# A change to a kernel

A Trainium2 kernel in Tile. Each change is traced through the code before it is run; then its result is given, and at the end why.

## The reference

~~~python
import numpy as np
import jax
import jax.numpy as jnp
def _softmax(x, axis=-1):
    return jax.nn.softmax(x, axis=axis)
def _gelu(x):
    return jax.nn.gelu(x, approximate=True)
def _silu(x):
    return jax.nn.silu(x)
def _sigmoid(x):
    return jax.nn.sigmoid(x)
def _layernorm(x, axis=-1, eps=1e-05):
    m = jnp.mean(x, axis=axis, keepdims=True)
    v = jnp.var(x, axis=axis, keepdims=True)
    return (x - m) / jnp.sqrt(v + eps)
def _scatter_add(tgt, idx, src, axis=0):
    return tgt.at[idx].add(src)
def _segment_sum(src, seg, n):
    return jax.ops.segment_sum(src, seg, n)
kernel_name = 'mk_seq_postln_d1_jaxref_r4_4009cc'
def setup_inputs(seed: int=0):
    np.random.seed(seed)
    _w = jnp.asarray
    def _L0_attn_setup():
        import jax, jax.numpy as jnp
        import numpy as np
        D_MODEL = 256
        NHEAD = 16
        HEAD_DIM = D_MODEL // NHEAD
        B, L = (4, 1024)
        LN_EPS = 1e-05
        def _retention(v, lam):
            def step(state, v_t):
                state = lam[None, :, None] * state + v_t
                return (state, state)
            v_l_first = jnp.swapaxes(v, 0, 1)
            init = jnp.zeros(v_l_first.shape[1:], dtype=v.dtype)
            _, states = jax.lax.scan(step, init, v_l_first)
            return jnp.swapaxes(states, 0, 1)
        key = jax.random.key(seed)
        ks = jax.random.split(key, 8)
        x = jax.random.normal(ks[0], (B, L, D_MODEL), dtype=jnp.float32)
        sin = jnp.zeros((L, HEAD_DIM), dtype=jnp.float32)
        cos = jnp.zeros((L, HEAD_DIM), dtype=jnp.float32)
        decay = jax.random.uniform(ks[1], (NHEAD, 2, 1), dtype=jnp.float32)
        scale = 0.02
        Wq = jax.random.normal(ks[2], (D_MODEL, D_MODEL), dtype=jnp.float32) * scale
        Wv = jax.random.normal(ks[3], (D_MODEL, D_MODEL), dtype=jnp.float32) * scale
        Wo = jax.random.normal(ks[4], (D_MODEL, D_MODEL), dtype=jnp.float32) * scale
        Wg = jax.random.normal(ks[5], (D_MODEL, D_MODEL), dtype=jnp.float32) * scale
        ln_g = jnp.ones((D_MODEL,), dtype=jnp.float32)
        ln_b = jnp.zeros((D_MODEL,), dtype=jnp.float32)
        return {'x': x, 'sin': sin, 'cos': cos, 'decay': decay, 'Wq': Wq, 'Wv': Wv, 'Wo': Wo, 'Wg': Wg, 'ln_g': ln_g, 'ln_b': ln_b}
    _L0_attn_in = _L0_attn_setup()
    def _L0_ffn_setup():
        import jax, jax.numpy as jnp
        import numpy as np
        TOP_K = 2
        N_EXPERTS = 8
        key = jax.random.key(seed)
        k_x, k_g, k_w1, k_w2 = jax.random.split(key, 4)
        B, S, d_in, d_hid, d_out, E = (8, 512, 256, 512, 256, N_EXPERTS)
        s_gate = float(np.sqrt(6.0 / (d_in + E)))
        s_w1 = float(np.sqrt(6.0 / (d_in + d_hid)))
        s_w2 = float(np.sqrt(6.0 / (d_hid + d_out)))
        x = jax.random.normal(k_x, (B, S, d_in), dtype=jnp.float32)
        gate_W = jax.random.uniform(k_g, (d_in, E), jnp.float32, -s_gate, s_gate)
        W1 = jax.random.uniform(k_w1, (E, d_in, d_hid), jnp.float32, -s_w1, s_w1)
        b1 = jnp.zeros((E, d_hid), jnp.float32)
        W2 = jax.random.uniform(k_w2, (E, d_hid, d_out), jnp.float32, -s_w2, s_w2)
        b2 = jnp.zeros((E, d_out), jnp.float32)
        return {'x': x, 'gate_W': gate_W, 'W1': W1, 'b1': b1, 'W2': W2, 'b2': b2}
    _L0_ffn_in = _L0_ffn_setup()
    _d = {'L0_attn_x': _L0_attn_in['x'], 'L0_attn_sin': _L0_attn_in['sin'], 'L0_attn_cos': _L0_attn_in['cos'], 'L0_attn_decay': _L0_attn_in['decay'], 'L0_attn_Wq': _L0_attn_in['Wq'], 'L0_attn_Wv': _L0_attn_in['Wv'], 'L0_attn_Wo': _L0_attn_in['Wo'], 'L0_attn_Wg': _L0_attn_in['Wg'], 'L0_attn_ln_g': _L0_attn_in['ln_g'], 'L0_attn_ln_b': _L0_attn_in['ln_b'], 'L0_ffn_gate_W': _L0_ffn_in['gate_W'], 'L0_ffn_W1': _L0_ffn_in['W1'], 'L0_ffn_b1': _L0_ffn_in['b1'], 'L0_ffn_W2': _L0_ffn_in['W2'], 'L0_ffn_b2': _L0_ffn_in['b2']}
    _x0 = _d['L0_attn_x']
    _d['L0_attn_x'] = jax.random.normal(jax.random.fold_in(jax.random.key(seed), 1), (2, 4096, 256), dtype=_x0.dtype)
    del _x0
    return _d
def reference(L0_attn_x, L0_attn_sin, L0_attn_cos, L0_attn_decay, L0_attn_Wq, L0_attn_Wv, L0_attn_Wo, L0_attn_Wg, L0_attn_ln_g, L0_attn_ln_b, L0_ffn_gate_W, L0_ffn_W1, L0_ffn_b1, L0_ffn_W2, L0_ffn_b2):
    def _L0_attn_ref(x, sin, cos, decay, Wq, Wv, Wo, Wg, ln_g, ln_b):
        import jax, jax.numpy as jnp
        import numpy as np
        D_MODEL = 256
        NHEAD = 16
        HEAD_DIM = D_MODEL // NHEAD
        B, L = (4, 1024)
        LN_EPS = 1e-05
        def _retention(v, lam):
            def step(state, v_t):
                state = lam[None, :, None] * state + v_t
                return (state, state)
            v_l_first = jnp.swapaxes(v, 0, 1)
            init = jnp.zeros(v_l_first.shape[1:], dtype=v.dtype)
            _, states = jax.lax.scan(step, init, v_l_first)
            return jnp.swapaxes(states, 0, 1)
        del sin, cos
        Bx, Lx, D = x.shape
        H = decay.shape[0]
        Dh = D // H
        q = (x @ Wq.T).reshape(Bx, Lx, H, Dh)
        v = (x @ Wv.T).reshape(Bx, Lx, H, Dh)
        lam = decay[:, 1, 0]
        state = _retention(v, lam)
        y = (q * state).reshape(Bx, Lx, D)
        mu = jnp.mean(y, axis=-1, keepdims=True)
        var = jnp.mean(jnp.square(y - mu), axis=-1, keepdims=True)
        y = (y - mu) * jax.lax.rsqrt(var + LN_EPS) * ln_g + ln_b
        gate = jax.nn.silu(x @ Wg.T)
        y = y * gate
        return y @ Wo.T
    def _L0_ffn_ref(x, gate_W, W1, b1, W2, b2):
        import jax, jax.numpy as jnp
        import numpy as np
        TOP_K = 2
        N_EXPERTS = 8
        E = W1.shape[0]
        d_in = x.shape[-1]
        d_out = W2.shape[-1]
        x_flat = x.reshape(-1, d_in)
        logits = x_flat @ gate_W
        gates = jax.nn.softmax(logits, axis=-1)
        tk_g, tk_i = jax.lax.top_k(gates, TOP_K)
        tk_g = tk_g / (jnp.sum(tk_g, axis=-1, keepdims=True) + 1e-08)
        cw = jnp.sum(jax.nn.one_hot(tk_i, E, dtype=x.dtype) * tk_g[..., None], axis=1)
        out = x_flat
        for e in range(E):
            h = jax.nn.relu(x_flat @ W1[e] + b1[e])
            out = out + cw[:, e:e + 1] * (h @ W2[e] + b2[e])
        return out.reshape(x.shape[:-1] + (d_out,))
    x = L0_attn_x
    x = _layernorm(x + _L0_attn_ref(x, L0_attn_sin, L0_attn_cos, L0_attn_decay, L0_attn_Wq, L0_attn_Wv, L0_attn_Wo, L0_attn_Wg, L0_attn_ln_g, L0_attn_ln_b), axis=-1)
    x = _layernorm(x + _L0_ffn_ref(x, L0_ffn_gate_W, L0_ffn_W1, L0_ffn_b1, L0_ffn_W2, L0_ffn_b2), axis=-1)
    return x
_drawn_inputs = setup_inputs
def setup_inputs(seed=0):
    import zlib
    import numpy as np
    out = dict(_drawn_inputs(seed))
    spreads = {'L0_attn_sin': (0.0, 0.1),
     'L0_attn_cos': (0.0, 0.1),
     'L0_attn_ln_g': (1.0, 0.6),
     'L0_attn_ln_b': (0.0, 0.57),
     'L0_ffn_b1': (0.0, 0.268),
     'L0_ffn_b2': (0.0, 0.1)}
    factors = {}
    for name, (base, spread) in spreads.items():
        noise = np.random.default_rng([zlib.crc32(name.encode()), seed]).standard_normal(out[name].shape)
        drawn = base * np.exp(spread * noise) if base else spread * noise
        out[name] = jnp.asarray(drawn.astype(out[name].dtype))
    for name, factor in factors.items():
        out[name] = (out[name] * factor).astype(out[name].dtype)
    return out
~~~

## The kernel

This version passes the check below.

~~~python
from contextlib import ExitStack
import concourse.bass as bass
import concourse.tile as tile
from concourse import mybir
from concourse.bass import ds, ts
from concourse.masks import make_identity
from concourse._compat import with_exitstack
FP = mybir.dt.float32
I32 = mybir.dt.int32
AF = mybir.ActivationFunctionType
ALU = mybir.AluOpType
AX = mybir.AxisListType
P = 128
TB = 512
NT = TB // P
SL = 256
EPS = 1e-5
FEW = 5
FIRST = 3
LAG = 1
ENG = mybir.EngineType
IN_ORDER = {ENG.PE, ENG.DVE, ENG.Activation, ENG.SP}
SYNC = mybir.DependencyInfo(mybir.DependencyClass.Sync, mybir.DependencyReason.DATA)
GROUPS = (13, 3)
@with_exitstack
def kernel_body(
    ctx: ExitStack,
    tc: tile.TileContext,
    x: bass.AP,
    decay: bass.AP,
    wqT: bass.AP,
    wvT: bass.AP,
    wgT: bass.AP,
    woT: bass.AP,
    ln_g: bass.AP,
    ln_b: bass.AP,
    gate_w: bass.AP,
    w1: bass.AP,
    b1: bass.AP,
    w2: bass.AP,
    b2: bass.AP,
    out: bass.AP,
):
    nc = tc.nc
    B, L, D = x.shape
    H = decay.shape[0]
    E, _, F = w1.shape
    NC = D // P
    NF = F // P
    NB = B * L // TB
    BPS = L // TB
    DH = D // H
    assert sum(GROUPS) == NB
    xb = x.rearrange("b (n t p) d -> (b n) p t d", t=NT, p=P)
    ob = out.rearrange("b (n t p) d -> (b n) p t d", t=NT, p=P)
    const = ctx.enter_context(tc.tile_pool(name="const", bufs=1))
    ctx.enter_context(tc.manual_schedule(engines=IN_ORDER))
    work = ctx.enter_context(tc.tile_pool(name="work", bufs=2))
    small = ctx.enter_context(tc.tile_pool(name="small", bufs=2))
    slot = ctx.enter_context(tc.tile_pool(name="slot", bufs=2))
    ROW = D + 8
    KEPT = NC * F + D + NF + 1
    dram = ctx.enter_context(tc.tile_pool(name="dram", bufs=1, space=bass.MemoryType.DRAM))
    ps_a = ctx.enter_context(tc.tile_pool(name="ps_a", bufs=3, space=bass.MemoryType.PSUM))
    ps_y = ctx.enter_context(tc.tile_pool(name="ps_y", bufs=2, space=bass.MemoryType.PSUM))
    ps_s = ctx.enter_context(tc.tile_pool(name="ps_s", bufs=3, space=bass.MemoryType.PSUM))
    lam_col = const.tile([P, NC], FP, tag="lam_col", name="lam_col")
    x_tiles = {}
    WIDE = 5
    wide_done = []
    def wide_tile(name):
        wide_done.append(False)
        t = work.tile([P, NT, D], FP, tag="x", name=name, bufs=WIDE)
        return t, len(wide_done) - 1
    def wide_is_free():
        return wide_done[-WIDE]
    def load_x(i):
        t, k = wide_tile(f"x_{i}")
        nc.sync.dma_start(out=t, in_=xb[i])
        x_tiles[i] = t, k
    def load_square(name, w):
        t = const.tile([P, NC, D], FP, tag=name, name=name)
        nc.sync.dma_start(out=t, in_=w.rearrange("(c p) o -> p c o", p=P))
        return t
    load_x(0)
    lam_row = const.tile([1, H], FP, tag="lam_row", name="lam_row")
    nc.sync.dma_start(out=lam_row, in_=decay[:, 1, :].rearrange("h x -> x h"))
    wv_sb = load_square("wv_sb", wvT)
    wg_sb = load_square("wg_sb", wgT)
    wq_sb = load_square("wq_sb", wqT)
    lng_sb = const.tile([P, NC], FP, tag="lng", name="lng_sb")
    nc.sync.dma_start(out=lng_sb, in_=ln_g)
    lnb_sb = const.tile([P, NC], FP, tag="lnb", name="lnb_sb")
    nc.sync.dma_start(out=lnb_sb, in_=ln_b)
    wo_sb = load_square("wo_sb", woT)
    gw_sb = const.tile([P, NC, E], FP, tag="gw", name="gw_sb")
    nc.sync.dma_start(out=gw_sb, in_=gate_w.rearrange("(c p) e -> p c e", p=P))
    ident = const.tile([P, P], FP, tag="ident", name="ident")
    make_identity(nc, ident)
    ones = const.tile([P, P], FP, tag="ones", name="ones")
    nc.vector.memset(ones, 1.0)
    tri = const.tile([P, P], FP, tag="tri", name="tri")
    nc.gpsimd.memset(tri, 0.0)
    nc.gpsimd.affine_select(
        out=tri, in_=tri, compare_op=ALU.is_gt, fill=-1.0, base=0,
        pattern=[[1, P]], channel_multiplier=-1,
    )
    lam_ch = const.tile([1, H, DH], FP, tag="lam_ch", name="lam_ch")
    nc.vector.tensor_copy(lam_ch, lam_row.unsqueeze(2).broadcast_to([1, H, DH]))
    eps_sb = const.tile([P, 1], FP, tag="eps", name="eps_sb")
    nc.vector.memset(eps_sb, EPS)
    half_neg = const.tile([P, NT, 1], FP, tag="half_neg", name="half_neg")
    nc.vector.memset(half_neg, -0.5)
    rank_sb = const.tile([P, NT, E], FP, tag="rank", name="rank_sb")
    for e in range(E):
        nc.vector.memset(rank_sb[:, :, e : e + 1], float(E - e))
    within = const.tile([P, E, NT + 1], FP, tag="within", name="within")
    nc.vector.memset(within, 1.0)
    nc.vector.memset(within[:, :, 0:1], 0.0)
    takes = []
    for k in range(2):
        takes.append(const.tile([P, E, NT + 1], FP, tag=f"take_{k}", name=f"take_{k}"))
        nc.vector.memset(takes[k][:, :, NT:], 0.0)
    load_x(1)
    load_x(2)
    kept = const.tile([P, E, KEPT], FP, tag="kept", name="kept")
    w2_sb = const.tile([P, E, NF, D], FP, tag="w2_sb", name="w2_sb")
    for e in range(E):
        nc.vector.memset(kept[:, e, KEPT - 1 :], float(E - e))
    def keep(e, after):
        dma = nc.sync.dma_start(
            out=w2_sb[:, e, :, :], in_=w2[e].rearrange("(c p) d -> p c d", p=P)
        )
        if after is not None:
            tc.add_manual_dep(dma.ins, after, SYNC, reason="not all at once")
        at = 0
        for src, n in (
            (w1[e].rearrange("(c p) f -> p c f", p=P), NC),
            (b2[e : e + 1].partition_broadcast(P), 1),
            (b1[:, ts(e, NF)].unsqueeze(1), 1),
        ):
            size = n * src.shape[-1]
            nc.sync.dma_start(
                out=kept[:, e, at : at + size].rearrange("p (c f) -> p c f", c=n), in_=src
            )
            at += size
    MAXS = 21
    m_tab = const.tile([1, MAXS, E], FP, tag="m_tab", name="m_tab")
    nc.gpsimd.iota(m_tab, [[1, MAXS], [0, E]], base=0, channel_multiplier=0,
                   allow_small_or_imprecise_dtypes=True)
    row_tab = const.tile([1, 2, MAXS, E], FP, tag="row_tab", name="row_tab")
    nc.gpsimd.iota(row_tab[:, 1], [[0, MAXS], [1, E]], base=0, channel_multiplier=0,
                   allow_small_or_imprecise_dtypes=True)
    m_rows = const.tile([1, 4, E], FP, tag="m_rows", name="m_rows")
    nc.vector.tensor_scalar_mul(m_rows, m_tab[:, :4, :], float(SL))
    NONE = 2 * TB * max(GROUPS)
    zeros = const.tile([P, 1, D], FP, tag="zeros", name="zeros")
    nc.gpsimd.memset(zeros, 0.0)
    none = const.tile([P, 2 * E - 1, ROW - D], FP, tag="none", name="none")
    nc.gpsimd.iota(none, [[P, 2 * E - 1], [0, ROW - D]], base=NONE, channel_multiplier=1,
                   allow_small_or_imprecise_dtypes=True)
    nc.gpsimd.memset(none[:, :, 1:2], 0.0)
    def put_none(rows, k, n):
        rows = rows.rearrange("(n p) d -> p n d", p=P)
        return (
            nc.gpsimd.dma_start(out=rows[:, :, :D], in_=zeros.broadcast_to([P, n, D])),
            nc.gpsimd.dma_start(out=rows[:, :, D:], in_=none[:, k : k + n, :]),
        )
    no_rows = dram.tile([E * P, ROW], FP, tag="no_rows", name="no_rows")
    number = const.tile([P, NT, ROW - D], FP, tag="number", name="number")
    nc.gpsimd.iota(number, [[2 * P, NT], [0, ROW - D]], base=0, channel_multiplier=2,
                   allow_small_or_imprecise_dtypes=True)
    class Group:
        def __init__(self, k, n_blocks):
            self.k, self.n_blocks = k, n_blocks
            self.full = max(0, 4 * n_blocks - 7)
            self.rest = 8 * n_blocks + 7 - 2 * self.full
            assert self.rest <= MAXS
            self.cap = n_blocks * TB + P
            self.dump = E * self.cap
            rows = self.dump + (E - 1) * P
            self.xs = dram.tile([rows, ROW], FP, tag=f"xs_{k}", name=f"xs_{k}")
            self.ys = dram.tile(
                [NONE + (2 * E - 1) * P, D], FP, tag=f"ys_{k}", name=f"ys_{k}"
            )
            self.first = const.tile([P, E], FP, tag=f"first_{k}", name=f"first_{k}")
            nc.gpsimd.iota(self.first, [[self.cap, E]], base=0, channel_multiplier=0,
                           allow_small_or_imprecise_dtypes=True)
            self.base = self.first
            self.taken = const.tile([1, E], FP, tag=f"taken_{k}", name=f"taken_{k}")
            nc.vector.memset(self.taken, 0.0)
            self.filled = []
            self.stored = []
            self.dumps = const.tile([1, MAXS, 1], FP, tag=f"dumps_{k}", name=f"dumps_{k}")
            nc.vector.tensor_scalar(
                self.dumps, m_tab[:, :, 0:1], float(E - 1 - self.rest), 0.0, ALU.add, ALU.max
            )
            nc.vector.tensor_scalar(
                self.dumps, self.dumps, float(P), float(self.dump), ALU.mult, ALU.add
            )
            self.off = const.tile([1, MAXS, E], FP, tag=f"off_{k}", name=f"off_{k}")
            nc.vector.scalar_tensor_tensor(
                self.off, m_tab, float(P), self.dumps.broadcast_to([1, MAXS, E]),
                ALU.mult, ALU.subtract,
            )
        def put(self, dma, filled=None):
            key = f"xs_{self.k}"
            tc.declare_no_dep(dma.ins, group=key, reason="rows of their own")
            tc.add_to_no_dep_group(key, dma.ins)
            (self.filled if filled is None else filled).append(dma.ins.name)
        def put_none(self, row, e):
            self.put(nc.gpsimd.dma_start(out=self.xs[ds(row, P), :], in_=no_rows[ts(e, P), :]))
        def get(self, dma, writers):
            tc.add_to_no_dep_group(f"xs_{self.k}", dma.ins)
            for name in writers:
                tc.add_manual_dep(dma.ins, name, SYNC, reason="rows written before")
        def store(self, dma):
            key = f"ys_{self.k}"
            tc.declare_no_dep(dma.ins, group=key, reason="rows of their own")
            tc.add_to_no_dep_group(key, dma.ins)
            self.stored.append(dma.ins.name)
    groups = [Group(k, n) for k, n in enumerate(GROUPS)]
    def put_nones(after):
        for dma in put_none(no_rows, 0, E):
            tc.add_manual_dep(dma.ins, after, SYNC, reason="weights come first")
        for gr in groups:
            for dma in put_none(gr.xs[gr.dump :, :], E, E - 1):
                tc.add_manual_dep(dma.ins, after, SYNC, reason="weights come first")
                gr.put(dma)
    place = {}
    for gr in groups:
        for j in range(gr.n_blocks):
            place[len(place)] = (gr, j)
    def rstd_of(var, name, last=False):
        n = var.shape[1]
        r = small.tile([P, n, 1], FP, tag="rstd", name=f"rstd_{name}", bufs=6)
        if last:
            nc.scalar.activation(r, var, AF.Sqrt, bias=eps_sb)
            nc.vector.reciprocal(r, r)
            return r
        nc.vector.tensor_scalar_add(r, var, EPS)
        nc.gpsimd.tensor_tensor(r, r, half_neg[:, :n, :], ALU.pow)
        return r
    def row_stats(src, name):
        mv = small.tile([P, NT, 2], FP, tag="mv", name=f"mv_{name}")
        for t in range(NT):
            st = small.tile([P, 6], FP, tag="bnst", name=f"bnst_{name}_{t}", bufs=4)
            nc.vector.bn_stats(st, src(t))
            nc.vector.bn_aggr(mv[:, t, :], st)
        return mv
    def normalise(dst, src, mv, r, name):
        less = small.tile([P, 2, 1], FP, tag="less2", name=f"less_{name}")
        nc.vector.scalar_tensor_tensor(
            less, mv[:, 2:, 0:1], -1.0, r[:, 2:, :], ALU.mult, ALU.mult
        )
        for t in range(2):
            nc.vector.tensor_scalar(
                dst[:, t, :], src(t), mv[:, t, 0:1], r[:, t, :], ALU.subtract, ALU.mult
            )
        for t in range(2, NT):
            nc.scalar.activation(
                dst[:, t, :], src(t), AF.Identity, bias=less[:, t - 2, :], scale=r[:, t, :]
            )
    def columns_of(src, dst, name):
        for c in range(NC):
            pt = ps_a.tile([P, TB], FP, tag="pa", name=f"pt_{name}_{c}")
            for t in range(NT):
                nc.tensor.transpose(pt[:, ts(t, P)], src[:, t, ts(c, P)], ident)
            nc.scalar.copy(dst[:, c, :], pt)
    def project(w, xT, o, name):
        ps = ps_a.tile([P, TB], FP, tag="pa", name=name)
        for c in range(NC):
            last = nc.tensor.matmul(
                ps, w[:, c, ts(o, P)], xT[:, c, :], start=(c == 0), stop=(c == NC - 1)
            )
        projected[0] = last.ins.name
        return ps
    projected = [None]
    states = {}
    x1s = {}
    slots = []
    def attention(i):
        x_t, x_k = x_tiles.pop(i)
        xT = work.tile([P, NC, TB], FP, tag="xT", name=f"xT_{i}", bufs=1)
        columns_of(x_t, xT, f"x_{i}")
        yield
        state = work.tile([P, NC, TB], FP, tag="state", name=f"state_{i}")
        for o in range(NC):
            v_ps = project(wv_sb, xT, o, f"v_{i}_{o}")
            first = i % BPS == 0
            nc.vector.tensor_tensor_scan(
                state[:, o, :],
                lam_col[:, o : o + 1].broadcast_to([P, TB]),
                v_ps,
                0.0 if first else states[i - 1][:, o, TB - 1 : TB],
                ALU.mult,
                ALU.add,
            )
        states[i] = state
        yield
        gate = work.tile([P, NC, TB], FP, tag="gate", name=f"gate_{i}")
        for o in range(NC):
            g_ps = project(wg_sb, xT, o, f"g_{i}_{o}")
            nc.scalar.activation(gate[:, o, :], g_ps, AF.Tanh, scale=0.5)
            nc.vector.scalar_tensor_tensor(
                gate[:, o, :], gate[:, o, :], 1.0, g_ps, ALU.add, ALU.mult
            )
        yield
        y = work.tile([P, NC, TB], FP, tag="y", name=f"y_{i}", bufs=1)
        for o in range(NC):
            q_ps = project(wq_sb, xT, o, f"q_{i}_{o}")
            nc.vector.tensor_tensor(y[:, o, :], q_ps, state[:, o, :], ALU.mult)
        yield
        yn = work.tile([P, NT, D], FP, tag="y", name=f"yn_{i}", bufs=1)
        yt = []
        for t2 in range(NT // 2):
            pt = ps_y.tile([P, 2, D], FP, tag="py", name=f"yt_{i}_{t2}")
            for u in range(2):
                for c in range(NC):
                    nc.tensor.transpose(
                        pt[:, u, ts(c, P)], y[:, c, ts(2 * t2 + u, P)], ident
                    )
            yt.append(pt)
        mv = row_stats(lambda t: yt[t // 2][:, t % 2, :], f"y{i}")
        r = rstd_of(mv[:, :, 1:2], f"y{i}")
        yield
        normalise(yn, lambda t: yt[t // 2][:, t % 2, :], mv, r, f"y{i}")
        yield
        yg = work.tile([P, NC, TB], FP, tag="yg", name=f"yg_{i}", bufs=1)
        for c in range(NC):
            pt = ps_a.tile([P, TB], FP, tag="pa", name=f"yc_{i}_{c}")
            for t in range(NT):
                nc.tensor.transpose(pt[:, ts(t, P)], yn[:, t, ts(c, P)], ident)
            nc.scalar.activation(
                yg[:, c, :], pt, AF.Identity,
                bias=lnb_sb[:, c : c + 1], scale=lng_sb[:, c : c + 1],
            )
            nc.vector.tensor_tensor(yg[:, c, :], yg[:, c, :], gate[:, c, :], ALU.mult)
        yield
        rr = work.tile([P, NT, ROW], FP, tag="x1", name=f"x1_{i}", bufs=3)
        nc.vector.tensor_scalar_add(rr[:, :, D:], number, float(2 * TB * place[i][1]))
        for t2 in range(NT // 2):
            o_ps = ps_a.tile([P, 2, D], FP, tag="pa", name=f"ao_{i}_{t2}")
            for u in range(2):
                for c in range(NC):
                    nc.tensor.matmul(
                        o_ps[:, u, :], yg[:, c, ts(2 * t2 + u, P)], wo_sb[:, c, :],
                        start=(c == 0), stop=(c == NC - 1),
                    )
            nc.vector.tensor_tensor(
                rr[:, 2 * t2 : 2 * t2 + 2, :D], o_ps, x_t[:, 2 * t2 : 2 * t2 + 2, :], ALU.add
            )
        wide_done[x_k] = True
        x1 = rr
        mv = row_stats(lambda t: rr[:, t, :D], f"a{i}")
        r = rstd_of(mv[:, :, 1:2], f"a{i}")
        yield
        normalise(x1[:, :, :D], lambda t: rr[:, t, :D], mv, r, f"a{i}")
        x1s[i] = x1
        yield
        x1T = work.tile([P, NC, TB], FP, tag="x1T", name=f"x1T_{i}", bufs=1)
        columns_of(x1, x1T, f"x1_{i}")
        yield
        lg_ps = ps_y.tile([P, NT, E], FP, tag="py", name=f"lg_{i}")
        for t in range(NT):
            for c in range(NC):
                nc.tensor.matmul(
                    lg_ps[:, t, :], x1T[:, c, ts(t, P)], gw_sb[:, c, :],
                    start=(c == 0), stop=(c == NC - 1),
                )
        def stat(name):
            return small.tile([P, NT, 1], FP, tag=name, name=f"{name}_{i}")
        def row(name):
            return small.tile([P, NT, E], FP, tag=name, name=f"{name}_{i}")
        def wide(s):
            return s.broadcast_to([P, NT, E])
        m = stat("m")
        nc.vector.tensor_reduce(m, lg_ps, AX.X, ALU.max)
        less = small.tile([P, NT, E + 1], FP, tag="less_lg", name=f"less_lg_{i}")
        nc.vector.tensor_tensor(less[:, :, :E], lg_ps, wide(m), ALU.subtract)
        hot = small.tile([P, 2, NT, E], FP, tag="hot", name=f"hot_{i}")
        eq = row("eq")
        nc.vector.scalar_tensor_tensor(
            eq, less[:, :, :E], 0.0, rank_sb, ALU.is_equal, ALU.mult
        )
        first = x1[:, :, D + 1 : D + 2]
        nc.vector.tensor_reduce(first, eq, AX.X, ALU.max)
        nc.vector.tensor_tensor(hot[:, 0], eq, wide(first), ALU.is_equal)
        rest = row("rest")
        nc.vector.scalar_tensor_tensor(
            rest, hot[:, 0], -3.0e38, less[:, :, :E], ALU.mult, ALU.add
        )
        nc.vector.tensor_reduce(less[:, :, E:], rest, AX.X, ALU.max)
        g = small.tile([P, NT, E + 1], FP, tag="g", name=f"g_{i}")
        nc.scalar.activation(g, less, AF.Exp)
        eq2 = row("eq2")
        nc.vector.tensor_tensor(eq2, rest, wide(less[:, :, E:]), ALU.is_equal)
        nc.vector.tensor_tensor(eq2, eq2, rank_sb, ALU.mult)
        best = stat("best")
        nc.vector.tensor_reduce(best, eq2, AX.X, ALU.max)
        nc.vector.tensor_tensor(hot[:, 1], eq2, wide(best), ALU.is_equal)
        gr, j = place[i]
        taken = takes[i % 2]
        nc.vector.tensor_tensor(
            taken[:, :, :NT].rearrange("p e t -> p t e"), hot[:, 0], hot[:, 1], ALU.add
        )
        upto = small.tile([P, E * (NT + 1)], FP, tag="upto", name=f"upto_{i}")
        nc.vector.tensor_tensor_scan(
            upto, within.rearrange("p e t -> p (e t)"), taken.rearrange("p e t -> p (e t)"),
            0.0, ALU.mult, ALU.add,
        )
        den = stat("den")
        nc.vector.tensor_reduce(den, g[:, :, :E], AX.X, ALU.add)
        nc.vector.scalar_tensor_tensor(den, den, 1e-8, g[:, :, E:], ALU.mult, ALU.add)
        nc.vector.tensor_scalar_add(den, den, 1.0)
        nc.vector.reciprocal(den, den)
        second = x1[:, :, D + 3 : D + 4]
        nc.vector.tensor_tensor(second, g[:, :, E:], den, ALU.mult)
        nc.vector.tensor_tensor(x1[:, :, D + 2 : D + 3], den, second, ALU.subtract)
        yield
        n_ps = ps_y.tile([P, E, NT + 1], FP, tag="py", name=f"n_{i}")
        nc.tensor.matmul(n_ps, ones, upto, start=True, stop=False)
        nc.tensor.matmul(
            n_ps, tri, taken.rearrange("p e t -> p (e t)"), start=False, stop=True
        )
        at = row("at")
        nc.vector.tensor_tensor(
            at, n_ps[:, :, :NT].rearrange("p e t -> p t e"),
            gr.base.unsqueeze(1).broadcast_to([P, NT, E]), ALU.add,
        )
        base = small.tile([P, E], FP, tag=f"base", name=f"base_{i}")
        nc.vector.tensor_tensor(base, n_ps[:, :, NT], gr.base, ALU.add)
        gr.base = base
        nc.vector.tensor_tensor(
            hot, hot, at.unsqueeze(1).broadcast_to([P, 2, NT, E]), ALU.mult
        )
        pos = small.tile([P, 2, NT, 1], I32, tag="pos", name=f"pos_{i}", bufs=3)
        with nc.allow_low_precision(reason="row numbers are whole and below 2 ** 24"):
            nc.vector.tensor_reduce(
                pos.rearrange("p k t o -> p (k t) o"), hot.rearrange("p k t e -> p (k t) e"),
                AX.X, ALU.add,
            )
        filled = gr.filled
        def scatter(t):
            for k in range(2):
                dma = nc.gpsimd.indirect_dma_start(
                    out=gr.xs,
                    out_offset=bass.IndirectOffsetOnAxis(ap=pos[:, k, t, :], axis=0),
                    in_=x1s[i][:, t, :],
                    in_offset=None,
                )
                gr.put(dma, filled)
                if paced[0] is not None:
                    tc.add_manual_dep(dma.ins, paced[0], SYNC, reason="not all at once")
        to_scatter.extend((scatter, t) for t in range(NT))
        schedule(gr, j)
        if i < FIRST or j == gr.n_blocks - 1:
            scatter_all()
        yield
    fresh = [0]
    to_scatter = []
    paced = [None]
    def scatter_some():
        if to_scatter:
            scatter, t = to_scatter.pop(0)
            scatter(t)
    def scatter_all():
        paced[0] = None
        while to_scatter:
            scatter_some()
    def schedule(gr, j):
        n = max(0, 4 * (j + 1) - 7) - max(0, 4 * j - 7)
        plan_slots(gr, f"{gr.k}_{j}", n, False)
        fresh[0] = n
        if j == gr.n_blocks - 1:
            ends = small.tile([1, E], I32, tag="s_ends", name=f"ends_{gr.k}")
            nc.vector.tensor_copy(ends, gr.base[:1, :])
            for e in range(E):
                row = nc.values_load(
                    ends[:, e : e + 1], engines=[ENG.Pool],
                    min_val=e * gr.cap, max_val=(e + 1) * gr.cap - P,
                )
                gr.put_none(row, e)
            plan_slots(gr, f"{gr.k}_rest", gr.rest, True)
    def plan_slots(gr, name, n, rest):
        if n == 0:
            return
        size = P if rest else SL
        def vec(tag, dtype=FP):
            return small.tile([1, E], dtype, tag=f"s_{tag}", name=f"{tag}_{name}")
        def tab(tag):
            return small.tile([1, MAXS, E], FP, tag=f"s_{tag}", name=f"{tag}_{name}")[:, :n, :]
        def wide(v):
            return v.unsqueeze(1).broadcast_to([1, n, E])
        gone = vec("gone")
        nc.vector.scalar_tensor_tensor(
            gone, gr.taken, float(P), gr.first[:1, :], ALU.mult, ALU.add
        )
        rows = vec("rows", I32)
        nc.vector.scalar_tensor_tensor(
            rows, gr.base[:1, :], float(size - 1 if rest else 0), gone, ALU.add, ALU.subtract
        )
        full = vec("full", I32)
        nc.vector.tensor_single_scalar(
            full, rows, size.bit_length() - 1, ALU.logical_shift_right
        )
        upto = vec("upto")
        nc.vector.tensor_tensor_scan(upto, ones[:1, :E], full, 0.0, ALU.mult, ALU.add)
        below = vec("below")
        nc.vector.tensor_tensor(below, upto, full, ALU.subtract)
        got = tab("got")
        nc.vector.tensor_tensor(got, wide(below), m_tab[:, :n, :], ALU.is_le)
        past = tab("past")
        nc.vector.tensor_tensor(past, wide(upto), m_tab[:, :n, :], ALU.is_le)
        nc.vector.tensor_tensor(got, got, past, ALU.subtract)
        row = vec("row")
        nc.vector.scalar_tensor_tensor(row, below, -float(size), gone, ALU.mult, ALU.add)
        if not rest:
            took = vec("take")
            nc.vector.tensor_reduce(took, got.rearrange("x m e -> x e m"), AX.X, ALU.add)
            nc.vector.scalar_tensor_tensor(
                gr.taken, took, float(size // P), gr.taken, ALU.mult, ALU.add
            )
        off = gr.off if rest else m_rows
        nc.vector.tensor_tensor(row_tab[:, 0, :n, :], wide(row), off[:, :n, :], ALU.add)
        both = small.tile([1, 2, MAXS, E], FP, tag="s_both", name=f"both_{name}", bufs=1)[:, :, :n, :]
        nc.vector.tensor_tensor(
            both, row_tab[:, :, :n, :], got.unsqueeze(1).broadcast_to([1, 2, n, E]), ALU.mult
        )
        plan = small.tile([1, 2, MAXS, 1], I32, tag="s_plan", name=f"plan_{name}", bufs=5)
        with nc.allow_low_precision(reason="row and expert numbers"):
            nc.vector.tensor_reduce(plan[:, :, :n, :], both, AX.X, ALU.add)
        if rest:
            nc.vector.tensor_tensor(
                plan[:, 0, :n, :], plan[:, 0, :n, :], gr.dumps[:, :n, :], ALU.add
            )
        for m in range(n):
            slots.append((gr, f"{name}_{m}", plan, m, size, gr.filled))
        gr.filled = []
    def load_slot(s):
        gr, name, plan, m, size, writers = s
        row = nc.values_load(
            plan[0:1, 0, m, :], engines=[ENG.SP],
            min_val=0, max_val=gr.dump + (E - 1) * P - size,
        )
        xg = slot.tile([P, SL // P, ROW], FP, tag="xg", name=f"xg_{name}", bufs=4)
        xg = xg[:, : size // P, :]
        gr.get(
            nc.sync.dma_start(
                out=xg, in_=gr.xs[ds(row, size), :].rearrange("(p t) d -> p t d", p=P),
            ),
            writers,
        )
        return gr, name, plan, m, size, xg
    def slot_weights(s):
        gr, name, plan, m, size, xg = s
        e = nc.values_load(
            plan[0:1, 1, m, :], engines=[ENG.Activation], min_val=0, max_val=E - 1
        )
        w1_t = slot.tile([P, 1, NC * F], FP, tag="w1", name=f"w1_{name}", bufs=3)
        nc.scalar.copy(w1_t, kept[:, ds(e, 1), : NC * F])
        wb = slot.tile([P, 1, KEPT - NC * F], FP, tag="wb", name=f"wb_{name}", bufs=4)
        nc.scalar.copy(wb, kept[:, ds(e, 1), NC * F :])
        w1_t = w1_t[:, 0, :].rearrange("p (c f) -> p c f", c=NC)
        return gr, name, plan, m, size, xg, w1_t, wb[:, 0, :]
    def slot_columns(s):
        gr, name, plan, m, size, xg, w1_t, wb = s
        xgT = slot.tile([P, NC, SL], FP, tag="xgT", name=f"xgT_{name}")[:, :, :size]
        pt = ps_s.tile([P, NC, SL], FP, tag="ps", name=f"xt_{name}")[:, :, :size]
        for c in range(NC):
            for t in range(size // P):
                nc.tensor.transpose(pt[:, c, ts(t, P)], xg[:, t, ts(c, P)], ident)
        nc.scalar.copy(xgT, pt)
        return gr, name, plan, m, size, xg, xgT, w1_t, wb
    def slot_first(s):
        gr, name, plan, m, size, xg, xgT, w1_t, wb = s
        b1_t = wb[:, D : D + NF]
        hT = slot.tile([P, NF, SL], FP, tag="hT", name=f"hT_{name}")[:, :, :size]
        per = TB // size
        for f0 in range(0, NF, per):
            ph = ps_s.tile([P, per, size], FP, tag="ps", name=f"ph_{name}_{f0}")
            for u in range(per):
                for c in range(NC):
                    mm = nc.tensor.matmul(
                        ph[:, u, :], w1_t[:, c, ts(f0 + u, P)], xgT[:, c, :],
                        start=(c == 0), stop=(c == NC - 1),
                    )
            for u in range(per):
                f = f0 + u
                nc.scalar.activation(
                    hT[:, f, :], ph[:, u, :], AF.Relu, bias=b1_t[:, f : f + 1]
                )
        paced[0] = mm.ins.name
        return gr, name, plan, m, size, xg, hT, wb
    def slot_second(s):
        gr, name, plan, m, size, xg, hT, wb = s
        n_t = size // P
        b2_t = wb[:, :D].unsqueeze(1)
        e = nc.values_load(plan[0:1, 1, m, :], engines=[ENG.PE], min_val=0, max_val=E - 1)
        y = slot.tile([P, SL // P, D], FP, tag="ysl", name=f"ysl_{name}", bufs=4)[:, :n_t, :]
        po = ps_s.tile([P, SL // P, D], FP, tag="ps", name=f"po_{name}")[:, :n_t, :]
        for t in range(n_t):
            for f in range(NF):
                mm = nc.tensor.matmul(
                    po[:, t, :], hT[:, f, ts(t, P)], w2_sb[:, ds(e, 1), f, :],
                    start=(f == 0), stop=(f == NF - 1),
                )
        paced[0] = mm.ins.name
        weight = slot.tile([P, SL // P, 1], FP, tag="weight", name=f"weight_{name}")[:, :n_t, :]
        to = slot.tile([P, SL // P, 1], I32, tag="to", name=f"to_{name}", bufs=4)[:, :n_t, :]
        mine = wb[:, D + NF :]
        nc.vector.scalar_tensor_tensor(
            to, xg[:, :, D + 1 : D + 2], mine, xg[:, :, D : D + 1], ALU.is_equal, ALU.add
        )
        nc.vector.scalar_tensor_tensor(
            weight, xg[:, :, D + 1 : D + 2], mine, xg[:, :, D + 2 : D + 3],
            ALU.is_equal, ALU.mult,
        )
        nc.vector.tensor_tensor(weight, weight, xg[:, :, D + 3 : D + 4], ALU.add)
        nc.vector.tensor_tensor(y, po, b2_t.broadcast_to([P, n_t, D]), ALU.add)
        for t in range(n_t):
            nc.vector.scalar_tensor_tensor(
                y[:, t, :], y[:, t, :], weight[:, t, :], xg[:, t, :D], ALU.mult, ALU.add
            )
        return gr, size, to, y
    def store_slot(s):
        gr, size, to, y = s
        for t in range(size // P):
            gr.store(nc.gpsimd.indirect_dma_start(
                out=gr.ys,
                out_offset=bass.IndirectOffsetOnAxis(ap=to[:, t, :], axis=0),
                in_=y[:, t, :],
                in_offset=None,
            ))
        left[gr.k] -= size // P
        if left[gr.k] == 0:
            to_load.extend((i, h) for i in place if place[i][0] is gr for h in range(HT))
    HT = NT // 2
    def load_sum(i, h):
        gr, j = place[i]
        if wide_is_free():
            y2, k = wide_tile(f"y2_{i}_{h}")
            y2 = y2.rearrange("p (t k) d -> p t k d", k=2)
        else:
            y2, k = work.tile([P, NT, ROW], FP, tag="x1", name=f"y2_{i}_{h}", bufs=3), None
            y2 = y2.rearrange("p t d -> p (t d)")[:, : NT * D]
            y2 = y2.rearrange("p (t k d) -> p t k d", k=2, d=D)
        dma = nc.sync.dma_start(
            out=y2,
            in_=gr.ys[ts(2 * j + h, TB), :].rearrange("(t p k) d -> p t k d", t=HT, p=P),
        )
        for name in gr.stored:
            tc.add_manual_dep(dma.ins, name, SYNC, reason="rows stored before")
        to_weigh.extend((i, h, t, y2, k) for t in range(HT))
        came.extend([clock[0]] * HT)
    def weigh(i, h, t, y2, k):
        if t == 0:
            stats[i, h] = small.tile([P, HT, 2], FP, tag="mvf", name=f"mvf_{i}_{h}", bufs=WIDE + 1)
        z = y2[:, t, 0, :]
        nc.vector.tensor_tensor(z, z, y2[:, t, 1, :], ALU.add)
        st = small.tile([P, 6], FP, tag="bnst", name=f"bnst_f{i}_{h}_{t}", bufs=4)
        nc.vector.bn_stats(st, z)
        nc.vector.bn_aggr(stats[i, h][:, t, :], st)
        if t == HT - 1:
            to_scale.append((i, h, y2, k))
    def scale_of(i, h, y2, k):
        r = rstd_of(stats[i, h][:, :, 1:2], f"f{i}_{h}", not any(left.values()))
        to_less.append((i, h, y2, k, r))
    def less_of(i, h, y2, k, r):
        less = small.tile([P, HT, 1], FP, tag="less", name=f"less_{i}_{h}", bufs=3)
        nc.vector.scalar_tensor_tensor(
            less, stats[i, h][:, :, 0:1], -1.0, r, ALU.mult, ALU.mult
        )
        to_end.append((i, h, y2, k, r, less))
    def end(i, h, y2, k, r, less):
        for t in range(HT):
            z = y2[:, t, 0, :]
            nc.scalar.activation(z, z, AF.Identity, bias=less[:, t, :], scale=r[:, t, :])
        to_write.append((i, h, y2, k))
    def write_out():
        for k in written:
            wide_done[k] = True
        written.clear()
        for i, h, y2, k in to_write:
            nc.sync.dma_start(out=ob[i][:, ts(h, HT), :], in_=y2[:, :, 0, :])
            if k is not None:
                written.append(k)
        to_write.clear()
    loaded, ready, turned, hidden, out_of = [], [], [], [], []
    to_load, to_weigh, to_scale, to_less = [], [], [], []
    to_end, to_write, written = [], [], []
    stats = {}
    left = {gr.k: 2 * gr.full + gr.rest for gr in groups}
    turn = [0]
    clock = [0]
    came = []
    WAY = 4
    debt = [0.0]
    def load_ahead():
        while slots and len(loaded) + len(ready) + len(turned) < 3:
            if to_scatter and len(slots) <= fresh[0]:
                if loaded or ready or turned:
                    break
                scatter_all()
            loaded.append(load_slot(slots.pop(0)))
    def turn_ahead():
        if not turned:
            weights_ahead()
        if ready and not turned:
            turned.append(slot_columns(ready.pop(0)))
    def weights_ahead():
        if loaded and not ready:
            ready.append(slot_weights(loaded.pop(0)))
    def combining():
        return to_load or to_weigh or to_scale or to_less or to_end or to_write
    def some_combining(n):
        write_out()
        while to_end:
            end(*to_end.pop(0))
        parts = list(to_less)
        to_less.clear()
        for k in range(n):
            if to_load and len(to_weigh) <= 2 * HT and wide_is_free():
                load_sum(*to_load.pop(0))
            elif to_weigh and came[0] + WAY <= clock[0]:
                came.pop(0)
                weigh(*to_weigh.pop(0))
            else:
                debt[0] += n - k
                break
        for part in parts:
            less_of(*part)
        while to_scale:
            scale_of(*to_scale.pop(0))
    def half():
        turn[0] ^= 1
        done, size = 0, P
        if turn[0] or not hidden:
            load_ahead()
            turn_ahead()
            if turned:
                size = done = turned[0][4]
                weights_ahead()
                hidden.append(slot_first(turned.pop(0)))
        if not done and (len(hidden) == 2 or (hidden and not turned and not slots)):
            size = done = hidden[0][4]
            out_of.append(slot_second(hidden.pop(0)))
        elif out_of:
            store_slot(out_of.pop(0))
        if done and not turn[0]:
            scatter_some()
        load_ahead()
        turn_ahead()
        if not any(left.values()):
            return done
        todo = 3 * len(to_load) + len(to_weigh)
        debt[0] += todo * size / (P * max(1, 2 * sum(left.values()) - 8))
        clock[0] += size // P
        due = int(debt[0])
        debt[0] -= due
        some_combining(due)
        return done
    steps = {i: attention(i) for i in range(NB)}
    next(steps[0])
    lam_flat = lam_ch.rearrange("x h d -> x (h d)")
    lam_ps = ps_a.tile([P, TB], FP, tag="pa", name="lam_ps")
    for c in range(NC):
        nc.tensor.transpose(lam_ps[:, c : c + 1], lam_flat[:, ts(c, P)], ident[:1, :1])
    nc.vector.tensor_copy(lam_col, lam_ps[:, :NC])
    to_keep = list(range(E))
    for i in range(NB + 2):
        now = sum(s[4] for s in slots + loaded) + sum(s[4] for s in ready + turned)
        now = 2 * min(5 * SL, now - SL * LAG * (i > FEW))
        def fill(parts):
            nonlocal now
            if to_keep:
                keep(to_keep.pop(0), projected[0])
            load_ahead()
            done, part = 0, now / parts
            while now > 0 and done < part:
                size = half() or SL
                done += size
                now -= size
        older, old, new, after = (
            steps[j] if 0 <= j < NB else iter(()) for j in (i - 2, i - 1, i, i + 1)
        )
        next(old, None)
        next(new, None)
        next(older, None)
        next(old, None)
        if i > FEW:
            fill(8)
        next(new, None)
        next(older, None)
        if i > FEW:
            fill(7)
        next(old, None)
        fill(6)
        next(new, None)
        if i == 0:
            nc.vector.tensor_scalar_mul(lng_sb, lng_sb, 0.5)
            nc.vector.tensor_scalar_mul(lnb_sb, lnb_sb, 0.5)
        if i == 1:
            put_nones(projected[0])
        fill(5)
        next(old, None)
        if 0 < i < NB - 2:
            load_x(i + 2)
        next(after, None)
        next(older, None)
        fill(4)
        next(old, None)
        fill(3)
        fill(2)
        fill(1)
    while half() or out_of:
        pass
    spare = 3
    while combining():
        while to_load and (wide_is_free() or spare > 0):
            spare -= not wide_is_free()
            load_sum(*to_load.pop(0))
        parts = list(to_less)
        to_less.clear()
        for _ in range(min(HT, len(to_weigh))):
            weigh(*to_weigh.pop(0))
        while to_scale:
            scale_of(*to_scale.pop(0))
        for part in parts:
            less_of(*part)
        while to_end:
            end(*to_end.pop(0))
        write_out()
def kernel(**inputs):
    import numpy as _np
    import concourse.bacc as _bacc
    import concourse.tile as _tile
    from concourse import mybir as _mybir
    from concourse.bass_utils import run_bass_kernel_spmd as _run
    a = {name[3:]: _np.asarray(v) for name, v in inputs.items()}
    def columns(v):
        return v.reshape(-1, P).T
    laid = {
        "x": a["attn_x"],
        "decay": a["attn_decay"],
        "wqT": a["attn_Wq"].T,
        "wvT": a["attn_Wv"].T,
        "wgT": a["attn_Wg"].T,
        "woT": a["attn_Wo"].T,
        "ln_g": columns(a["attn_ln_g"]),
        "ln_b": columns(a["attn_ln_b"]),
        "gate_w": a["ffn_gate_W"],
        "w1": a["ffn_W1"],
        "b1": columns(a["ffn_b1"]),
        "w2": a["ffn_W2"],
        "b2": a["ffn_b2"],
    }
    nc = _bacc.Bacc("TRN2", target_bir_lowering=False, num_devices=1)
    arrays, args = {}, []
    for name, v in laid.items():
        v = _np.ascontiguousarray(v)
        arrays[f"in_{name}_dram"] = v
        args.append(nc.dram_tensor(f"in_{name}_dram", v.shape, _mybir.dt.from_np(v.dtype), kind="ExternalInput").ap())
    args.append(nc.dram_tensor("out_0_dram", laid["x"].shape, _mybir.dt.float32, kind="ExternalOutput").ap())
    with _tile.TileContext(nc) as tc:
        kernel_body(tc, *args)
    r = _run(nc, [arrays], core_ids=[0])
    return r.results[0]["out_0_dram"]
~~~

## The check

Each version is built for the chip and then run in the instruction-level simulator with its race detector on. The run must end, and the outputs must be finite and agree with the reference within bounds. A version can fail by a data race, a semaphore race, a deadlock, NaN or inf, wrong values, a read of memory that it has not written, or a refusal by the build. The simulator fills memory that was never written with NaN and refuses most reads of bytes that still belong to an earlier tile. Tile gives a tile its slot at its first write; tiles of one tag take their slots in the order in which the code first writes them, while other ready work may be reordered; a deadlock over slots is found when the kernel is built. The race detector takes semaphore waits and drains, with what follows from them, as order. Queue order serves between TensorE's matmuls and transposes, except in the row-tile case below; on another engine it does not order a compute instruction's write after an earlier compute instruction's read, whatever the distance. It also counts as data races, when nothing orders them, two engines on one PSUM bank and 32-partition quadrant, reads included; two matmuls from different row tiles of one tiling mode into one bank and quadrant; and two Pool instructions in which different Q7 cores both read or both write the same 16 partitions, the cores being counted from each operand's start partition. A wait on an engine's compute instruction covers its earlier compute instructions. Most reads of SBUF or PSUM bytes last written under another tensor's name are refused, padding included.

## Change 1, to the kernel above

~~~diff
--- before.py
+++ after.py
@@ -631,6 +631,7 @@
                 out_offset=bass.IndirectOffsetOnAxis(ap=to[:, t, :], axis=0),
                 in_=y[:, t, :],
                 in_offset=None,
+                compute_op=ALU.add,
             ))
         left[gr.k] -= size // P
         if left[gr.k] == 0:
~~~

### Trace

1. The diff has one hunk, in `store_slot`. It adds `compute_op=ALU.add` to the `nc.gpsimd.indirect_dma_start` whose destination is `gr.ys`. The destination is the DRAM tile of tag `ys_0` or `ys_1`, shape `[NONE + (2 * E - 1) * P, D]`, fp32. The index is `to[:, t, :]` and the source is `y[:, t, :]`. No pool tag, shape, PSUM bank or index changes.

2. Is the operand legal for its engine? The Trainium skill's DMA page ties accumulation during a DMA to SWDGE, that is, to GpSimd. This transfer is issued from `nc.gpsimd`, and both `y` and `gr.ys` are FP, so no cast is mixed in. Indirect accumulate-add is named there as an existing form. The builder's handling of the argument is not printed. By engine and dtype the suspicion closes.

3. What does the transfer now do? Before, it wrote `ys[to] = y`. Now each of the 128 rows is `ys[to] = ys[to] + y`. The same page warns that an accumulate reads its destination and writes it later. So every destination row becomes an input and needs an earlier writer.

4. Who writes `ys` before the first store? The allocation is `self.ys = dram.tile(...)` in `Group.__init__`, with no DMA after it. `put_none` is applied to `no_rows` and to `gr.xs[gr.dump :, :]`, never to `ys`. `Group.put_none` writes `self.xs`. `scatter` writes `gr.xs`. The only DMA whose destination is `gr.ys` is the changed one in `store_slot`. `load_sum` only reads `gr.ys`. The `zeros` constant goes only to `rows[:, :, :D]` of those `xs` and `no_rows` destinations. Thus nothing seeds `ys`.

5. Could a row be met twice, so that a first visit seeds it? Group 0 has 13 blocks. `NONE = 2 * 512 * 13 = 13312`, and its `ys` has 13312 + 15 * 128 = 15232 rows. A token row carries `number + 2 * TB * j`: for block 0, t = 0, partition 5, that is 10. `to` is 10 for its second expert and 11 where `xg[D+1] == mine`. Each of its two slots therefore names a different row.
   In block 6 the base is 6144, and t = 1, partition 0 gives 6144 + 256 = 6400 or 6401. The last block, j = 12, t = 3, partition 127 gives 12288 + 768 + 254 = 13310 or 13311, below `NONE`. Every real row is named exactly once, and that one accumulate is its first access.

6. What of the filler rows? `none` gives 13312 + 128k + p, with k from 0 to 14. Its column 1 is 0, while `mine` is `E - e`, at least 1, so `is_equal` gives 0 and `to` stays at 13312 + 128k + p. The largest is 13312 + 14 * 128 + 127 = 15231, the last row. Bounds hold. `load_sum` reads `ts(2 * j + h, TB)`, ending at (2 * 12 + 2) * 512 = 13312, so filler rows never reach the output; they are read by the accumulate all the same.

7. Does the read-modify-write open a race? `gr.store` declares the stores free of dependencies in group `ys_k`. Two stores in flight are unordered, which would lose an addition if they shared bytes. By steps 5 and 6 the real rows are disjoint, and within one DMA the 128 indices are distinct. The filler blocks are 8 expert blocks and 7 dump blocks with separate k. A detector that took the whole tensor as read would be an unseen mechanism; by row addresses there is no overlap. The later reader waits: `load_sum` adds a Sync dependency on each name in `gr.stored`. The race suspicion closes on the `to` values.

8. Follow the value. The first `store_slot` adds finite `y` to bytes of `ys` that were never written. The simulator fills such memory with NaN, so the sum written to the row is NaN in all 256 columns. The stated refusal concerns bytes that belong to an earlier tile, and `ys_0` and `ys_1` have tags of their own in a `bufs=1` pool, so the fill value is what is read.
   `weigh` then does `tensor_tensor(z, z, y2[:, t, 1, :], ALU.add)`. `bn_stats` takes NaN into the mean and variance, `activation` in `end` yields NaN, and `write_out` stores it to `ob[i]`. All tokens of both groups are affected.

9. Weighing: control flow, slot plans and indices come from `xs`, `base` and `plan`, none of which read `ys`, so no deadlock follows. The certain fault on every schedule is the accumulation onto unseeded DRAM. It should first show as NaN, either at the DMA or in the output. A direct report as an uninitialised read is the nearest alternative, and a builder objection is less likely. Zero-filled DRAM would let it pass, but the stated NaN fill speaks against that.

Verdict before the run: it produces NaN or inf (chance of passing: 4 in 100).

### Result

The version produced NaN or inf.

~~~text
NonfiniteError: ys_0_162 has 131072 nan elements, 100%
~~~

## Trying a fix

Steps 4 and 8 found this: the added `compute_op=ALU.add` reads unseeded `ys`. The 131072 NaNs in `ys_0_162` match 512 rows of 256, likely one `load_sum` source. A repair must zero both `ys` tiles and order every store after that, despite the declared exemption.

~~~diff
--- before.py
+++ after.py
@@ -192,4 +192,5 @@
             self.filled = []
             self.stored = []
+            self.zeroed = []
             self.dumps = const.tile([1, MAXS, 1], FP, tag=f"dumps_{k}", name=f"dumps_{k}")
             nc.vector.tensor_scalar(
@@ -219,4 +220,6 @@
             tc.declare_no_dep(dma.ins, group=key, reason="rows of their own")
             tc.add_to_no_dep_group(key, dma.ins)
+            for name in self.zeroed:
+                tc.add_manual_dep(dma.ins, name, SYNC, reason="rows zeroed before")
             self.stored.append(dma.ins.name)
     groups = [Group(k, n) for k, n in enumerate(GROUPS)]
@@ -228,4 +231,11 @@
                 tc.add_manual_dep(dma.ins, after, SYNC, reason="weights come first")
                 gr.put(dma)
+            blank = gr.ys.rearrange("(n p) d -> p n d", p=P)
+            for at in range(0, blank.shape[1], 17):
+                n = min(17, blank.shape[1] - at)
+                dma = nc.sync.dma_start(
+                    out=blank[:, at : at + n, :], in_=zeros.broadcast_to([P, n, D])
+                )
+                gr.zeroed.append(dma.ins.name)
     place = {}
     for gr in groups:
~~~

Each `ys` has 15232 rows, so seven DMAs of 17 * 128 rows zero all of it. They are issued at `i == 1`, before block 1 gives the first slot, and each store waits for all seven. No tile or PSUM space is added. The risks are the many dependencies per store and a detector that treats unordered accumulates over the whole tensor as overlapping; the rows themselves are disjoint. Chance of passing: 84 in 100.

The patched version passed the check.

The run confirms that a zero seed ordered before the stores cures the fault with the accumulate kept; the patched version was not run on a chip. Each store waits for all seven zeroing DMAs of its group, coarser than its rows need. Group 1 also zeroes rows 3072 to 13311, which nothing uses. The manual dependencies were not tested alone. `Group.__init__` could hold the zeroing too.

## Why change 1 failed

The deciding rule is that an accumulating DMA reads its destination (Trainium skill, DMA page), so each row needs an earlier writer. Before the change a plain store overwrote its row, and `load_sum` read only rows that such stores had written, so the missing seed was harmless. On a chip, whatever the DRAM held before would be added to every row, since nothing zeroes it (not run); the result would be right only where that happened to be zero.

The trace in hindsight. The forecast was right. Step 4 decided it, by listing the writers of `ys` and finding only the changed store; step 3 supplied the rule. Step 2 rested on unprinted builder handling of `compute_op`; the run reached NaN, so the build accepted it. Step 9 left open where NaN would show, "either at the DMA or in the output". The size fits the read of `ys` in `load_sum`, before any output, and the report was NaN, not an uninitialised read. Step 7 closed the race suspicion by disjoint rows. The patched version bears this out: it keeps the accumulating stores unordered among themselves, and it passed.

To carry over. When a DMA store gains an accumulate op, list every earlier writer of its destination rows; if none seeds them, the first addition takes in unwritten memory, even where all indices are unique and ordered.
